# A change to a kernel

A Trainium2 kernel in raw Bass. Each change is traced through the code before it is run; then its result is given, and at the end why.

## The inputs

From the reference program:

~~~python
kernel_name = 'mk_vit_tower_cls_d1_tok_img256_r4_650479'
~~~

The reference program's inputs, by name, type and shape:

~~~text
x: float32 [4, 64, 64, 64]
cls_tok: float32 [1, 1, 64]
L0_tok_conv1_w: float32 [16, 64]
L0_tok_conv1_b: float32 [16]
L0_tok_bn_gamma: float32 [16]
L0_tok_bn_beta: float32 [16]
L0_tok_bn_mean: float32 [16]
L0_tok_bn_var: float32 [16]
L0_tok_conv2_w: float32 [9, 16]
L0_tok_conv2_b: float32 [9]
L0_attn_W_Q: float32 [64, 64]
L0_attn_W_K: float32 [64, 64]
L0_attn_W_V: float32 [64, 64]
L0_ffn_Wg: float32 [64, 8]
L0_ffn_bg: float32 [8]
L0_ffn_W1: float32 [8, 64, 128]
L0_ffn_b1: float32 [8, 128]
L0_ffn_W2: float32 [8, 128, 64]
L0_ffn_b2: float32 [8, 64]
~~~

## The kernel

This version passes the check below.

~~~python
import concourse.bass as bass
from concourse import mybir
from contextlib import ExitStack
F32 = mybir.dt.float32
F32R = mybir.dt.float32r
ACT = mybir.ActivationFunctionType
ALU = mybir.AluOpType
AX = mybir.AxisListType
P = 128
D = 64
NB = 4
IMG = 64
HW = IMG * IMG
SEQ = HW + 1
C = 128
CPT = 4
NT = CPT * C
TURNS = 8
LAST = 2 * TURNS
XW = IMG + 2
E = 8
HID = 128
TAPS = 9
CR = 16
GAMMA = 0.96875
DECAY = GAMMA ** C
LN_EPS = 1e-5
BN_EPS = 1e-5
OFF = -(2.0 ** 100)
K_CONV1, K_CONV2, K_BN, K_CB2, K_SEL, K_HEAD = 0, 32, 160, 165, 166, 168
K_QK, K_WV, K_TABC, K_CAUSAL, K_WG, K_BG, K_ORDER, K_BODY = 0, 256, 384, 640, 768, 776, 784, 792
def build(nc, x, xs, cls, head, bodyk, w1hi, w1lo, w2, b2, tabq, tabk, out):
    ctx = ExitStack()
    with ctx:
        def sb(name, shape, dt=F32):
            return ctx.enter_context(nc.sbuf_tensor(name, shape, dt))
        def sem(name):
            return ctx.enter_context(nc.semaphore(name))
        wdd = nc.dram_tensor("wdd", [2, 2 * TAPS, HW], F32, kind="Internal").ap()
        ident = sb("ident", [P, P])
        head_t = sb("head_t", [P, K_HEAD])
        conv1_t, conv2_t = head_t[:, K_CONV1:K_CONV1 + 2 * CR], head_t[:, K_CONV2:K_CONV2 + P]
        bn_t, cb2_t, selt = head_t[:, K_BN:K_BN + 5], head_t[:, K_CB2:K_CB2 + 1], head_t[:, K_SEL:K_SEL + 2]
        body_t = sb("body_t", [P, K_BODY])
        qk_t, wv_t = body_t[:, K_QK:K_QK + 256], body_t[:, K_WV:K_WV + P]
        tabc_t, causal_t = body_t[:, K_TABC:K_TABC + 2 * C], body_t[:, K_CAUSAL:K_CAUSAL + C]
        wg_raw, bg_t, order_t = (body_t[:, k:k + E] for k in (K_WG, K_BG, K_ORDER))
        bn_s = sb("bn_s", [P, 4])
        neghalf = sb("neghalf", [P, 8])
        warm = sb("warm", [P, 8])
        w1_hi = sb("w1_hi", [P, E * HID], F32R)
        w1_lo = sb("w1_lo", [P, E * HID], F32R)
        w2_t = sb("w2_t", [P, E * D])
        b2_t = sb("b2_t", [P, 2 * P], F32R)
        wg_t = sb("wg_t", [P, 2 * E], F32R)
        tabq_t = sb("tabq_t", [P, HW])
        tabk_t = sb("tabk_t", [P, HW])
        ximg = sb("ximg", [P, HW])
        y_c = sb("y_c", [P, 2, NT])
        wsb = sb("wsb", [P, 2, NT])
        wd = [sb(f"wd{p}", [P, 2, TAPS, IMG]) for p in range(2)]
        xt = [sb(f"xt{i}", [P, CPT, 2, 3, XW]) for i in range(2)]
        prod = sb("prod", [P, TAPS, 8, D])
        h1 = [sb(f"h1_{i}", [P, 8, D]) for i in range(3)]
        h2 = [sb(f"h2_{i}", [P, 8, D]) for i in range(3)]
        xm = [sb(f"xm{i}", [P, 8, D]) for i in range(2)]
        sq = [sb(f"sq{i}", [P, 8, D]) for i in range(2)]
        st = [sb(f"st{i}", [P, 4, 8]) for i in range(2)]
        ztok = [sb(f"ztok{i}", [P, 8, D]) for i in range(2)]
        z_t = sb("z_t", [P, NT])
        q_t = sb("q_t", [P, 2, NT])
        km = sb("km", [P, 2, CPT, 2 * D])
        kd = sb("kd", [P, 2, CPT, 2 * D])
        k_t = sb("k_t", [P, 2, NT])
        prob = sb("prob", [P, 2, CPT, C])
        at_sb = sb("at_sb", [P, NT])
        u_cls = sb("u_cls", [P, D])
        u_car = sb("u_car", [P, 2, D])
        u_in = sb("u_in", [P, CPT, 2, D])
        z2tok = sb("z2tok", [P, 8, D])
        aux = sb("aux", [P, 8, D])
        f1_t = [sb(f"f1_t{i}", [P, 2 * NT], F32R) for i in range(2)]
        f2_t = [sb(f"f2_t{i}", [P, 2 * NT], F32R) for i in range(2)]
        gs = sb("gs", [P, 5, 8, E])
        gm = sb("gm", [P, 2, 8])
        hid = sb("hid", [P, 8, NT])
        y_sb = sb("y_sb", [P, NT])
        o_t = sb("o_t", [P, 8, D])
        w1_raw = hid[:, 0:2, :].rearrange("p a b -> p (a b)")
        w1_aux = hid[:, 2:4, :].rearrange("p a b -> p (a b)")
        w1_tmp = hid[:, 4:6, :].rearrange("p a b -> p (a b)")
        b2_raw, b2_tmp = hid[:, 6, 0:2 * P], hid[:, 7, 0:2 * P]
        zb = [ctx.enter_context(nc.psum_tensor(f"zb{i}", [P, NT], F32)) for i in range(3)]
        yb = ctx.enter_context(nc.psum_tensor("yb", [P, NT], F32))
        mb = ctx.enter_context(nc.psum_tensor("mb", [P, 4, NT], F32))
        ld_cls, ld_head, ld_body, ld_ffn, ld_tabs = (
            sem("ld_cls"), sem("ld_head"), sem("ld_body"), sem("ld_ffn"), sem("ld_tabs"))
        ld_x = [sem(f"ld_x{i}") for i in range(3)]
        ld_xt = [sem(f"ld_xt{i}") for i in range(2)]
        wd_out = [[sem(f"wd_out{p}{r}") for r in range(2)] for p in range(2)]
        ld_wd = [sem(f"ld_wd{p}") for p in range(2)]
        stored_out = sem("stored_out")
        id_steps, pool_steps, vec_steps = sem("id_steps"), sem("pool_steps"), sem("vec_steps")
        guards, bn_scale, bn_bias, ffn_hi, ffn_w = (
            sem("guards"), sem("bn_scale"), sem("bn_bias"), sem("ffn_hi"), sem("ffn_w"))
        conv1_done, relu_done, conv2_done, wd_sb = sem("conv1_done"), sem("relu_done"), sem("conv2_done"), sem("wd_sb")
        tap_mul, pool_sum, first_ps = sem("tap_mul"), sem("pool_sum"), sem("first_ps")
        centred, squared, sumsq, var_eps, rstd, normed = (
            [sem(f"{n}{i}") for i in (1, 2)] for n in ("centred", "squared", "sumsq", "var_eps", "rstd", "normed"))
        zt_ps, z_sb, q_ps, q_sb, k_ps = sem("zt_ps"), sem("z_sb"), sem("q_ps"), sem("q_sb"), sem("k_ps")
        k_mul, k_rot, kt_ps, kt_sb = sem("k_mul"), sem("k_rot"), sem("kt_ps"), sem("kt_sb")
        sc_ps, prob_sb, du_ps, u_done = sem("sc_ps"), sem("prob_sb"), sem("du_ps"), sem("u_done")
        pz_ps, pz_sb, at_ps, h2_done, du_used = sem("pz_ps"), sem("pz_sb"), sem("at_ps"), sem("h2_done"), sem("du_used")
        gt_ps, f1_hi, f1_lo, gate_ps, gate_read = (
            sem("gt_ps"), sem("f1_hi"), sem("f1_lo"), sem("gate_ps"), sem("gate_read"))
        gated, f2_ps, f2_sb = sem("gated"), sem("f2_ps"), sem("f2_sb")
        hid_ps, hid_sb, y_ps, y_ev, yt_ps, o_done = (
            sem("hid_ps"), sem("hid_sb"), sem("y_ps"), sem("y_ev"), sem("yt_ps"), sem("o_done"))
        def upto(t, per, j, first):
            return j if t == 0 else (t - 1) * per + first + j
        def batches(t):
            return 1 if t == 0 else 2
        def chunks(t):
            return 1 if t == 0 else CPT
        def width(t):
            return 1 if t == 0 else 8
        def hidden(f, s):
            return upto(f, 16, s, 8)
        def is_turn(t, first=0):
            return first <= t <= LAST
        def pair(t):
            return (t - 1) // TURNS
        def place(t):
            return (t - 1) % TURNS
        FIRST_PE = 5
        def pool_adds(q):
            return (TAPS - 1) * max(q - 1, 0)
        BODIES = range(-2, LAST + 2)
        block = ctx.enter_context(nc.Block())
        @block.sync
        def _(sp):
            half = HW // 2
            for r in range(2):
                sp.dma_start(ximg[:, r * half:(r + 1) * half], x[0][:, r * half:(r + 1) * half]).then_inc(ld_x[r], 16)
            def load_xt(q):
                if q > 2:
                    sp.wait_ge(tap_mul, 6 * (q - 2))
                c0 = CPT * place(q)
                sp.dma_start(xt[q % 2][:, :, :, :, :], xs[pair(q)][:, c0:c0 + CPT]).then_inc(ld_xt[q % 2], 16)
            def weights(p):
                rows = IMG // 2
                for r in range(2):
                    sp.wait_ge(wd_sb, 2 * p + r + 1)
                    sp.dma_start(wdd[p].rearrange("k (r j s) -> r k j s", r=2, j=4)[r], wsb[0:8 * TAPS, r, :])\
                      .then_inc(wd_out[p][r], 16)
                for r in range(2):
                    sp.wait_ge(wd_out[p][r], 16)
                    for c in range(2):
                        lo = D * c + rows * r
                        sp.dma_start(wd[p][lo:lo + rows, :, :, :].rearrange("h b k w -> h (b k) w"),
                                     wdd[p].rearrange("k (r h w) -> r h k w", r=2, w=IMG)[r]).then_inc(ld_wd[p], 16)
            load_xt(1)
            for dst, src in ((w1_raw, w1hi), (w1_aux, w1lo), (w2_t[:, :], w2), (b2_raw, b2)):
                sp.dma_start(dst, src).then_inc(ld_ffn, 16)
            weights(0)
            sp.wait_ge(conv1_done, 2)
            sp.dma_start(ximg[:, :], x[1]).then_inc(ld_x[2], 16)
            sp.dma_start(tabq_t[:, 0:NT], tabq[:, 0:NT]).then_inc(ld_tabs, 16)
            sp.dma_start(tabk_t[:, 0:NT], tabk[:, 0:NT]).then_inc(ld_tabs, 16)
            load_xt(2)
            sp.dma_start(tabq_t[:, NT:], tabq[:, NT:]).then_inc(ld_tabs, 16)
            sp.dma_start(tabk_t[:, NT:], tabk[:, NT:]).then_inc(ld_tabs, 16)
            load_xt(3)
            weights(1)
            def store_out(f):
                sp.wait_ge(o_done, f + 1)
                if f == 0:
                    sp.dma_start(out[:, 0, :], o_t[0:NB, 0, :]).then_inc(stored_out, 16)
                    return
                for b in range(2):
                    row = 1 + place(f) * NT
                    dst = out[2 * pair(f) + b, row:row + NT, :]
                    sp.dma_start(dst.rearrange("(c p) w -> p c w", p=C),
                                 o_t[:, :, :].rearrange("p (c b) d -> p b c d", b=2)[:, b]).then_inc(stored_out, 16)
            for f in BODIES:
                if is_turn(f - 1):
                    store_out(f - 1)
                if is_turn(f + 6, 4):
                    load_xt(f + 6)
            sp.wait_ge(stored_out, 16 + 32 * LAST)
        @block.gpsimd
        def _(pool):
            pool.memset(ident[:, :], 0.0).then_inc(id_steps, 1)
            pool.memset(aux[:, :, :], 0.0).then_inc(id_steps, 1)
            pool.memset(neghalf[:, :], -0.5).then_inc(id_steps, 1)
            pool.wait_ge(id_steps, 3)
            pool.memset(aux[:, :, 8:10], 1.0).then_inc(guards, 1)
            pool.affine_select(out=ident[:, :], in_=ident[:, :], compare_op=ALU.not_equal, fill=1.0,
                               base=0, pattern=[[-1, P]], channel_multiplier=1).then_inc(guards, 1)
            def rsqrt(i, j):
                w = width(j)
                pool.wait_ge(sumsq[i], j + 1)
                pool.tensor_scalar(st[i][:, 2, 0:w], st[i][:, 1, 0:w], 1.0, LN_EPS, ALU.mult, ALU.add)\
                    .then_inc(var_eps[i], 1)
                pool.wait_ge(var_eps[i], j + 1)
                pool.tensor_tensor(st[i][:, 3, 0:w], st[i][:, 2, 0:w], neghalf[:, 0:w], ALU.pow).then_inc(rstd[i], 1)
            def add(q, a):
                pool.wait_ge(tap_mul, 6 * (q - 1) + 2 * (a // 3) + 2)
                if a > 1:
                    pool.wait_ge(pool_sum, pool_adds(q - 1) + a - 1)
                acc = h1[q % 3][:, :, :]
                pool.tensor_tensor(acc, prod[:, 0] if a == 1 else acc, prod[:, a], ALU.add).then_inc(pool_sum, 1)
            pool.wait_ge(ld_head, 16)
            pool.tensor_scalar(bn_s[:, 0:1], bn_t[:, 4:5], 1.0, BN_EPS, ALU.mult, ALU.add).then_inc(pool_steps, 1)
            pool.wait_ge(pool_steps, 1)
            pool.tensor_tensor(bn_s[:, 1:2], bn_s[:, 0:1], neghalf[:, 0:1], ALU.pow).then_inc(bn_scale, 1)
            rsqrt(0, 0)
            def adds(q, lo, hi):
                if is_turn(q, 2):
                    for a in range(lo, hi):
                        add(q, a)
            rsqrt(0, 1)
            rsqrt(1, 0)
            adds(2, 1, 9)
            rsqrt(0, 2)
            adds(3, 1, 3)
            for f in range(0, LAST + 2):
                n, m, q = f + 1, f + 3, f + 4
                if f == 0:
                    rsqrt(1, 1)
                    adds(3, 3, 9)
                elif is_turn(n):
                    rsqrt(1, n)
                    pool.wait_ge(normed[1], n + 1)
                adds(q, 1, 5)
                if is_turn(m, 1):
                    rsqrt(0, m)
                    pool.wait_ge(normed[0], m + 1)
                adds(q, 5, 9)
        @block.scalar
        def _(act):
            act.dma_start(head_t[:, :], head).then_inc(ld_head, 16)
            act.dma_start(h1[0][:, 0, :], cls.to_broadcast([P, D])).then_inc(ld_cls, 16)
            act.dma_start(body_t[:, :], bodyk).then_inc(ld_body, 16)
            def square(i, j):
                w = width(j)
                act.wait_ge(centred[i], j + 1)
                act.activation(sq[i][:, 0:w, :], xm[i][:, 0:w, :], ACT.Square, scale=0.125).then_inc(squared[i], 1)
            def z_out(t):
                act.wait_ge(zt_ps, t + 1)
                if t == 0:
                    act.activation(z_t[0:D, 0:C], mb[0:D, 1, 0:C], ACT.Copy).then_inc(z_sb, 1)
                else:
                    act.activation(z_t[:, :], mb[:, 1, :], ACT.Copy).then_inc(z_sb, 1)
            def pz_out(t):
                act.wait_ge(pz_ps, t + 1)
                rows, w = D * batches(t), chunks(t) * C
                act.activation(at_sb[0:rows, 0:w], mb[0:rows, 0, 0:w], ACT.Copy).then_inc(pz_sb, 1)
            def kt_out(t, b):
                n = chunks(t) * C
                act.wait_ge(kt_ps, upto(t, 2, b + 1, 1))
                act.activation(k_t[:, b, 0:n], mb[:, b, 0:n], ACT.Copy).then_inc(kt_sb, 1)
            def f1_high(n):
                w = chunks(n) * C
                act.wait_ge(gt_ps, n + 1)
                for b in range(batches(n)):
                    half = slice(D * b, D * b + D)
                    act.activation(f1_t[n % 2][half, b * NT:b * NT + w], mb[half, 3, 0:w], ACT.Copy).then_inc(f1_hi, 1)
            def f2_high(n):
                w = chunks(n) * C
                act.wait_ge(f1_hi, upto(n, 2, batches(n), 1))
                for b in range(batches(n)):
                    cols = slice(b * NT, b * NT + w)
                    act.activation(f2_t[n % 2][0:D, cols], f1_t[n % 2][D * b:D * b + D, cols].bitcast(F32), ACT.Copy)\
                       .then_inc(f2_sb, 1)
            def f2_out(n):
                w = chunks(n) * C
                act.wait_ge(f2_ps, n + 1)
                for b in range(batches(n)):
                    act.activation(f2_t[n % 2][D:2 * D, b * NT:b * NT + w], mb[D * b:D * b + D, 3, 0:w], ACT.Copy)\
                       .then_inc(f2_sb, 1)
            def gelu(f, s):
                w = chunks(f) * C
                act.wait_ge(hid_ps, upto(f, 16, s + 1, 8))
                act.activation(hid[:, s % 8, 0:w], zb[hidden(f, s) % 3][:, 0:w], ACT.Gelu).then_inc(hid_sb, 1)
            def y_out(f):
                w = chunks(f) * C
                act.wait_ge(y_ps, f + 1)
                rows = P if f > 0 else D
                act.activation(y_sb[0:rows, 0:w], yb[0:rows, 0:w], ACT.Copy).then_inc(y_ev, 1)
            def relu(p, r):
                if r == 0:
                    act.wait_ge(bn_bias, 1)
                act.wait_ge(conv1_done, 2 * p + r + 1)
                act.activation(y_c[:, r, :], zb[r][:, :], ACT.Relu, bias=bn_s[:, 2:3], scale=bn_s[:, 1:2])\
                   .then_inc(relu_done, 1)
            def wd_bias(p, r):
                act.wait_ge(conv2_done, 2 * p + r + 1)
                if p:
                    act.wait_ge(wd_out[0][r], 16)
                act.activation(wsb[:, r, :], (yb, zb[2])[r][:, :], ACT.Identity, bias=cb2_t[:, 0:1]).then_inc(wd_sb, 1)
            act.wait_ge(id_steps, 3)
            act.activation(warm[:, :], neghalf[:, :], ACT.Gelu)
            relu(0, 0)
            wd_bias(0, 0)
            square(0, 0)
            relu(0, 1)
            wd_bias(0, 1)
            z_out(0)
            kt_out(0, 0)
            pz_out(0)
            act.wait_ge(ld_ffn, 64)
            act.activation(w1_tmp.bitcast(F32R), w1_aux, ACT.Copy).then_inc(ffn_hi, 1)
            act.activation(w1_hi[:, :], w1_raw, ACT.Copy).then_inc(ffn_hi, 1)
            act.activation(b2_tmp.bitcast(F32R), b2_raw, ACT.Copy).then_inc(ffn_hi, 1)
            act.activation(wg_t[:, 0:E], wg_raw, ACT.Copy).then_inc(ffn_hi, 1)
            square(0, 1)
            square(1, 0)
            z_out(1)
            for r in range(2):
                relu(1, r)
            for r in range(2):
                wd_bias(1, r)
            for f in range(-1, LAST + 2):
                n, t, m = f + 1, f + 2, f + 3
                nb = batches(f)
                def gelus(lo, hi):
                    for s in range(lo, hi):
                        if is_turn(f) and s % 2 < nb:
                            gelu(f, s if nb == 2 else s // 2)
                gelus(0, 2)
                if is_turn(n, 1):
                    square(1, n)
                gelus(2, 8)
                if is_turn(n):
                    f1_high(n)
                gelus(8, 10)
                if is_turn(n):
                    f2_high(n)
                gelus(10, 12)
                if f == 0:
                    f2_out(n)
                if is_turn(t, 1):
                    kt_out(t, 0)
                    kt_out(t, 1)
                gelus(12, 16)
                if is_turn(n) and f != 0:
                    f2_out(n)
                if is_turn(m, 1):
                    square(0, m)
                if is_turn(t, 1):
                    pz_out(t)
                if is_turn(m, 1):
                    z_out(m)
                if is_turn(f):
                    y_out(f)
        @block.tensor
        def _(pe):
            def token_t(i, tok, t):
                if t == 0:
                    return pe.transpose(mb[0:D, i, 0:C], tok[:, 0, :], ident[:, :])
                for c in range(CPT):
                    last = pe.transpose(mb[:, i, c * C:c * C + C],
                                        tok[:, 2 * c:2 * c + 2, :].rearrange("p b d -> p (b d)"), ident[:, :])
                return last
            def z_mm(t):
                pe.wait_ge(normed[0], t + 1)
                if t > 1:
                    pe.wait_ge(prob_sb, upto(t - 1, 2, 2, 1))
                token_t(1, ztok[t % 2], t).then_inc(zt_ps, 1)
            def q_mm(t):
                w = chunks(t) * C
                pe.wait_ge(z_sb, t + 1)
                if t > 0:
                    pe.wait_ge(pz_sb, t)
                for b in range(batches(t)):
                    half = slice(D * b, D * b + D)
                    pe.matmul(mb[:, b, 0:w], qk_t[half, 0:P], z_t[half, 0:w], start=True, stop=True).then_inc(q_ps, 1)
            def k_mm(t):
                pe.wait_ge(q_sb, t + 1)
                for c in range(chunks(t)):
                    cols = slice(c * C, c * C + C)
                    for b in range(batches(t)):
                        half = slice(D * b, D * b + D)
                        last = pe.matmul(mb[:, b, cols], z_t[half, cols], qk_t[half, P:2 * P], start=True, stop=True)
                last.then_inc(k_ps, 1)
            def gt_mm(n):
                pe.wait_ge(normed[1], n + 1)
                pe.wait_ge(h2_done, n + 1)
                token_t(3, z2tok, n).then_inc(gt_ps, 1)
            def gate_mm(n):
                if n == 0:
                    pe.wait_ge(ffn_w, 1)
                pe.wait_ge(f1_lo, upto(n, 2, batches(n), 1))
                if n > 1:
                    pe.wait_ge(o_done, n - 1)
                for b in range(batches(n)):
                    for c in range(chunks(n)):
                        k, col = 2 * c + b, b * NT + c * C
                        last = pe.matmul(mb[:, 2, k * 16:k * 16 + 16], f1_t[n % 2][:, col:col + C], wg_t[:, :],
                                         start=True, stop=True)
                last.then_inc(gate_ps, 1)
            def kt_mm(t, b):
                pe.wait_ge(k_rot, upto(t, 2, b + 1, 1))
                for c in range(chunks(t)):
                    last = pe.transpose(mb[:, b, c * C:c * C + C], kd[:, b, c, :], ident[:, :])
                last.then_inc(kt_ps, 1)
            def score_mm(t, b):
                pe.wait_ge(kt_sb, upto(t, 2, b + 1, 1))
                for c in range(chunks(t)):
                    cols = slice(c * C, c * C + C)
                    last = pe.matmul(mb[:, b, cols], k_t[:, b, cols], q_t[:, b, cols], start=True, stop=True)
                last.then_inc(sc_ps, 1)
            def f2_mm(n):
                pe.wait_ge(gated, n + 1)
                token_t(3, aux, n).then_inc(f2_ps, 1)
            def du_mm(t, n):
                z = ztok[t % 2]
                if t == 0:
                    pe.matmul(mb[:, 2, 0:D], kd[0:1, 0, 0, :], z[0:1, 0, :], start=True, stop=True).then_inc(du_ps, 1)
                    return
                if is_turn(n):
                    pe.wait_ge(gate_read, n + 1)
                for b in range(2):
                    for c in range(CPT):
                        k = CPT * b + c
                        for half in (0, D):
                            last = pe.matmul(mb[half:half + D, 2, k * D:k * D + D], kd[:, b, c, half:half + D],
                                             z[:, 2 * c + b, :], start=True, stop=True)
                last.then_inc(du_ps, 1)
            def pz_mm(t):
                pe.wait_ge(prob_sb, upto(t, 2, batches(t), 1))
                if t > 0:
                    pe.wait_ge(u_done, t)
                for c in range(chunks(t)):
                    cols = slice(c * C, c * C + C)
                    for b in range(batches(t)):
                        last = pe.matmul(mb[D * b:D * b + D, 0, cols], ztok[t % 2][:, 2 * c + b, :], prob[:, b, c, :],
                                         start=True, stop=t == 0)
                    if t > 0:
                        for b in range(2):
                            u = u_car[:, b, :] if c == 0 else u_in[:, c, b, :]
                            last = pe.matmul(mb[D * b:D * b + D, 0, cols], u, q_t[:, b, cols], start=False, stop=True)
                last.then_inc(pz_ps, 1)
            def at_mm(t, n):
                pe.wait_ge(pz_sb, t + 1)
                if is_turn(n):
                    pe.wait_ge(f2_sb, upto(n, 4, 2 * batches(n), 2))
                if t == 0:
                    pe.matmul(mb[:, 3, 0:D], at_sb[0:D, 0:C], wv_t[0:D, 0:D], start=True, stop=True).then_inc(at_ps, 1)
                    return
                for c in range(CPT):
                    cols = slice(c * C, c * C + C)
                    last = pe.matmul(mb[:, 3, cols], at_sb[:, cols], wv_t[:, :], start=True, stop=True)
                last.then_inc(at_ps, 1)
            def w1_mm(f, s):
                nb, w = batches(f), chunks(f) * C
                e, b = s // nb, s % nb
                if e == 0:
                    pe.wait_ge(f2_sb, upto(f, 4, nb + b + 1, 2))
                    pe.wait_ge(f1_lo, upto(f, 2, b + 1, 1))
                if f == 0 and s == 0:
                    pe.wait_ge(relu_done, 4)
                z = zb[hidden(f, s) % 3]
                if f == 0 and s == 2:
                    pe.wait_ge(wd_sb, 4)
                if hidden(f, s) > 2:
                    pe.wait_ge(hid_sb, hidden(f, s) - 2)
                cols, we = slice(b * NT, b * NT + w), slice(e * HID, e * HID + HID)
                pe.matmul(z[:, 0:w], w1_hi[:, we], f1_t[f % 2][:, cols], start=True, stop=False)
                pe.matmul(z[:, 0:w], w1_lo[:, we], f2_t[f % 2][:, cols], start=False, stop=True)\
                  .then_inc(hid_ps, 1)
            def w2_mm(f, e):
                nb, w = batches(f), chunks(f) * C
                y = yb
                if e == 0:
                    if f == 0:
                        pe.wait_ge(wd_sb, 4)
                    else:
                        pe.wait_ge(y_ev, f)
                    for b in range(nb):
                        rows = P if nb == 2 else D
                        pe.matmul(y[0:rows, 0:w], b2_t[:, b * P:b * P + rows], f2_t[f % 2][:, b * NT:b * NT + w],
                                  start=b == 0, stop=False)
                pe.wait_ge(hid_sb, upto(f, 16, nb * e + nb, 8))
                for b in range(nb):
                    last = pe.matmul(y[D * b:D * b + D, 0:w], w2_t[:, e * D:e * D + D], hid[:, (nb * e + b) % 8, 0:w],
                                     start=False, stop=e == E - 1)
                if e == E - 1:
                    last.then_inc(y_ps, 1)
            def yt_mm(f):
                pe.wait_ge(y_ev, f + 1)
                if f > 0:
                    pe.wait_ge(o_done, f)
                if f + 1 <= LAST:
                    pe.wait_ge(du_used, min(f + 3, LAST + 1))
                if f == 0:
                    pe.transpose(mb[:, 2, 0:D], y_sb[0:D, 0:C], ident[0:D, 0:D]).then_inc(yt_ps, 1)
                    return
                for c in range(CPT):
                    last = pe.transpose(mb[:, 2, c * C:c * C + C], y_sb[:, c * C:c * C + C], ident[:, :])
                last.then_inc(yt_ps, 1)
            def conv1_mm(p, r):
                pe.wait_ge(ld_x[2 if p else r], 16)
                for j in range(4):
                    lo = (4 * r + j) * NT
                    last = pe.matmul(zb[r][32 * j:32 * j + 32, :], conv1_t, ximg[:, lo:lo + NT],
                                     start=True, stop=True)
                last.then_inc(conv1_done, 1)
            def conv2_mm(p, r):
                pe.wait_ge(relu_done, 2 * p + r + 1)
                pe.matmul((yb, zb[2])[r][:, :], conv2_t, y_c[:, r, :], start=True, stop=True).then_inc(conv2_done, 1)
            def first_mm():
                for k in range(FIRST_PE):
                    if k % 3 == 0:
                        pe.wait_ge(tap_mul, 2 * (k // 3) + 2)
                    last = pe.matmul(mb[:, 2, :], ident[:, :], prod[:, k].rearrange("p c d -> p (c d)"),
                                     start=k == 0, stop=k == FIRST_PE - 1)
                last.then_inc(first_ps, 1)
            pe.wait_ge(ld_head, 16)
            for r in range(2):
                conv1_mm(0, r)
                conv2_mm(0, r)
            pe.wait_ge(guards, 2)
            z_mm(0)
            pe.wait_ge(ld_body, 16)
            q_mm(0)
            k_mm(0)
            kt_mm(0, 0)
            score_mm(0, 0)
            du_mm(0, -1)
            pz_mm(0)
            at_mm(0, -1)
            pe.wait_ge(du_used, 1)
            first_mm()
            z_mm(1)
            for r in range(2):
                conv1_mm(1, r)
            for r in range(2):
                conv2_mm(1, r)
            for f in range(-1, LAST + 2):
                n, t, m = f + 1, f + 2, f + 3
                nb = batches(f)
                def w1(lo, hi):
                    for s in range(lo, hi):
                        if is_turn(f) and s % 2 < nb:
                            w1_mm(f, s if nb == 2 else s // 2)
                def w2(e):
                    if is_turn(f):
                        w2_mm(f, e)
                w1(0, 4)
                if is_turn(f - 1):
                    yt_mm(f - 1)
                if is_turn(t, 1):
                    q_mm(t)
                w1(4, 8)
                w2(0)
                w2(1)
                if is_turn(n):
                    gt_mm(n)
                if is_turn(t, 1):
                    k_mm(t)
                w1(8, 12)
                if is_turn(n):
                    gate_mm(n)
                w2(2)
                w2(3)
                if f == 0:
                    f2_mm(n)
                if is_turn(t, 1):
                    kt_mm(t, 0)
                    kt_mm(t, 1)
                w1(12, 16)
                if is_turn(t, 1):
                    score_mm(t, 0)
                    score_mm(t, 1)
                w2(4)
                w2(5)
                if is_turn(t, 1):
                    du_mm(t, n)
                if is_turn(n) and f != 0:
                    f2_mm(n)
                w2(6)
                if is_turn(t, 1):
                    pz_mm(t)
                if f == -1:
                    at_mm(t, n)
                if is_turn(m, 1):
                    z_mm(m)
                w2(7)
                if is_turn(t, 2):
                    at_mm(t, n)
        @block.vector
        def _(dve):
            made = [0]
            def step(ins):
                ins.then_inc(vec_steps, 1)
                made[0] += 1
            def settled():
                dve.wait_ge(vec_steps, made[0])
            def bc(stat, w):
                return stat[:, 0:w].unsqueeze(2).broadcast_to([P, w, D])
            def norm_centre(i, src, j):
                w = width(j)
                step(dve.tensor_reduce(st[i][:, 0, 0:w], src[:, 0:w, :], AX.X, ALU.add))
                settled()
                dve.scalar_tensor_tensor(xm[i][:, 0:w, :], bc(st[i][:, 0, :], w), -1.0 / D, src[:, 0:w, :],
                                         ALU.mult, ALU.add).then_inc(centred[i], 1)
            def norm_sum(i, j):
                w = width(j)
                dve.wait_ge(squared[i], j + 1)
                dve.tensor_reduce(st[i][:, 1, 0:w], sq[i][:, 0:w, :], AX.X, ALU.add).then_inc(sumsq[i], 1)
            def norm_scale(i, j, z):
                w = width(j)
                dve.wait_ge(rstd[i], j + 1)
                dve.wait_ge(centred[i], j + 1)
                dve.tensor_tensor(z[:, 0:w, :], xm[i][:, 0:w, :], bc(st[i][:, 3, :], w), ALU.mult)\
                   .then_inc(normed[i], 1)
            def mul(q, i):
                di, b = i // 2, i % 2
                if i == 0:
                    dve.wait_ge(ld_xt[q % 2], 16 * ((q + 1) // 2))
                    if q in (1, TURNS + 1):
                        dve.wait_ge(ld_wd[pair(q)], 64)
                if q > 1 and b == 0:
                    if q == 2:
                        dve.wait_ge(first_ps, 1)
                    else:
                        dve.wait_ge(pool_sum, pool_adds(q - 2) + 3 * di + 2)
                at = xt[q % 2][:, :, b, di, :]
                win = bass.AP(at.tensor, at.offset, [at.ap[0], [1, 3], [6 * XW, CPT], [1, IMG]])
                w = wd[pair(q)][:, b, 3 * di:3 * di + 3, :].unsqueeze(2).broadcast_to([P, 3, CPT, IMG])
                dst = prod[:, 3 * di:3 * di + 3].rearrange("p k (c b) d -> p b k c d", b=2)[:, b]
                dve.tensor_tensor(dst, win, w, ALU.mult).then_inc(tap_mul, 1)
            def first_sum():
                last = prod[:, TAPS - 1]
                dve.wait_ge(tap_mul, 6)
                for k in range(FIRST_PE, TAPS - 1):
                    step(dve.tensor_tensor(last, last, prod[:, k], ALU.add))
                    settled()
                dve.wait_ge(first_ps, 1)
                step(dve.tensor_tensor(h1[1][:, :, :], last, mb[:, 2, :].rearrange("p (c d) -> p c d", d=D), ALU.add))
                settled()
            def f1_low(n):
                w = chunks(n) * C
                for b in range(batches(n)):
                    dve.wait_ge(f1_hi, upto(n, 2, b + 1, 1))
                    half, other = slice(D * b, D * b + D), slice(D - D * b, 2 * D - D * b)
                    cols = slice(b * NT, b * NT + w)
                    dve.tensor_tensor(f1_t[n % 2][other, cols], mb[half, 3, 0:w],
                                      f1_t[n % 2][half, cols].bitcast(F32), ALU.subtract).then_inc(f1_lo, 1)
            def q_rot(t):
                nb, w = batches(t), chunks(t) * C
                dve.wait_ge(q_ps, upto(t, 2, nb, 1))
                tab = tabc_t[:, 0:C] if t == 0 else tabq_t[:, place(t) * NT:place(t) * NT + NT]
                dve.tensor_tensor(q_t[:, 0:nb, 0:w], mb[:, 0:nb, 0:w], tab.unsqueeze(1).broadcast_to([P, nb, w]),
                                  ALU.mult).then_inc(q_sb, 1)
            def k_rotate(t):
                nb, n = batches(t), chunks(t)
                dve.wait_ge(k_ps, t + 1)
                kp = mb[:, 0:nb, 0:n * C]
                tab = tabc_t[:, C:2 * C] if t == 0 else tabk_t[:, place(t) * NT:place(t) * NT + NT]
                dve.tensor_tensor(km[:, 0:nb, 0:n, :].rearrange("p b c k -> p b (c k)"), kp,
                                  tab.unsqueeze(1).broadcast_to([P, nb, n * C]), ALU.mult).then_inc(k_mul, 1)
            def k_double(t, b):
                n = chunks(t)
                dve.wait_ge(k_mul, t + 1)
                src = km[:, b, 0:n, :]
                dst = kd[:, b, 0:n, :].rearrange("p c (r d) -> p c r d", r=2)
                one = src[:, :, 0:D].unsqueeze(2).broadcast_to([P, n, 2, D])
                two = src[:, :, D:2 * D].unsqueeze(2).broadcast_to([P, n, 2, D])
                dve.tensor_tensor(dst, one, two, ALU.add).then_inc(k_rot, 1)
            def probs(t, b):
                n = chunks(t)
                dve.wait_ge(sc_ps, upto(t, 2, b + 1, 1))
                mask = causal_t if t > 0 else ident
                dve.tensor_tensor(prob[:, b, 0:n, :],
                                  mb[:, b, 0:n * C].rearrange("p (c k) -> p c k", k=C),
                                  mask[:, 0:C].unsqueeze(1).broadcast_to([P, n, C]), ALU.mult).then_inc(prob_sb, 1)
            du = mb[:, 2, :].rearrange("p (b c d) -> p c b d", b=2, c=CPT)
            def states(t):
                if t > 0 and place(t) == 0:
                    for b in range(2):
                        step(dve.tensor_copy(u_car[:, b, :], u_cls[:, :]))
                    settled()
                dve.wait_ge(du_ps, t + 1)
                if t > 0:
                    dve.wait_ge(du_used, t)
                if t == 0:
                    dve.tensor_scalar(u_cls[:, :], mb[:, 2, 0:D], GAMMA, None, ALU.mult).then_inc(du_used, 1)
                    return
                for c in range(CPT - 1):
                    prev = u_car[:, :, :] if c == 0 else u_in[:, c, :, :]
                    ins = dve.scalar_tensor_tensor(u_in[:, c + 1, :, :], prev, DECAY, du[:, c], ALU.mult, ALU.add)
                    if c == CPT - 2:
                        ins.then_inc(u_done, 1)
                    else:
                        step(ins)
                        settled()
            def attended(t):
                dve.wait_ge(at_ps, t + 1)
                w = width(t)
                dve.tensor_tensor(h2[t % 3][:, 0:w, :], h1[t % 3][:, 0:w, :],
                                  mb[:, 3, 0:w * D].rearrange("p (c d) -> p c d", d=D), ALU.add).then_inc(h2_done, 1)
                if t > 0:
                    dve.wait_ge(u_done, t)
                    dve.scalar_tensor_tensor(u_car[:, :, :], u_in[:, CPT - 1, :, :], DECAY, du[:, CPT - 1],
                                             ALU.mult, ALU.add).then_inc(du_used, 1)
            def gates(t):
                n = width(t)
                dve.wait_ge(gate_ps, t + 1)
                ps = mb[:, 2, 0:n * 16].rearrange("p (c e) -> p c e", e=16)
                g, ge, left, one1, one2 = (gs[:, i, 0:n, :] for i in range(5))
                best, pick = gm[:, 0, 0:n], gm[:, 1, 0:n]
                def wide(a):
                    return a.unsqueeze(2).broadcast_to([P, n, E])
                step(dve.tensor_tensor(g, ps[:, :, 0:E], bg_t.unsqueeze(1).broadcast_to([P, n, E]), ALU.add))
                settled()
                dve.tensor_tensor(g, g, ps[:, :, E:2 * E], ALU.add).then_inc(gate_read, 1)
                dve.wait_ge(gate_read, t + 1)
                for one in (one1, one2):
                    step(dve.tensor_reduce(best, g, AX.X, ALU.max))
                    settled()
                    step(dve.tensor_tensor(ge, g, wide(best), ALU.is_ge))
                    settled()
                    step(dve.tensor_tensor(ge, ge, order_t.unsqueeze(1).broadcast_to([P, n, E]), ALU.mult))
                    settled()
                    step(dve.tensor_reduce(pick, ge, AX.X, ALU.max))
                    settled()
                    step(dve.tensor_tensor(one, ge, wide(pick), ALU.is_equal))
                    settled()
                    if one is one1:
                        step(dve.scalar_tensor_tensor(g, one, -3.0e38, g, ALU.mult, ALU.add))
                        settled()
                step(dve.tensor_tensor(left, one1, one2, ALU.add))
                settled()
                if t > 0:
                    dve.wait_ge(f2_ps, t)
                step(dve.tensor_scalar(aux[:, 0:n, 0:E], left, -1.0, 1.0, ALU.mult, ALU.add))
                step(dve.tensor_copy(aux[:, 0:n, 10:18], left))
                dve.tensor_copy(aux[:, 0:n, 18:26], left).then_inc(gated, 1)
            def finish(f):
                w = width(f)
                if f > 0:
                    dve.wait_ge(stored_out, 32 * f - 16)
                dve.wait_ge(yt_ps, f + 1)
                dve.tensor_tensor(o_t[:, 0:w, :], h2[f % 3][:, 0:w, :],
                                  mb[:, 2, 0:w * D].rearrange("p (c d) -> p c d", d=D), ALU.add).then_inc(o_done, 1)
            def bn_fold():
                dve.wait_ge(ld_head, 16)
                dve.wait_ge(bn_scale, 1)
                step(dve.tensor_tensor(bn_s[:, 1:2], bn_s[:, 1:2], bn_t[:, 1:2], ALU.mult))
                step(dve.tensor_tensor(bn_s[:, 3:4], bn_t[:, 0:1], bn_t[:, 3:4], ALU.subtract))
                settled()
                dve.scalar_tensor_tensor(bn_s[:, 2:3], bn_s[:, 3:4], bn_s[:, 1:2], bn_t[:, 2:3], ALU.mult, ALU.add)\
                   .then_inc(bn_bias, 1)
            def ffn_weights():
                dve.wait_ge(ffn_hi, 4)
                step(dve.scalar_tensor_tensor(w1_lo[:, :], w1_tmp, selt[:, 0:1], w1_aux, ALU.mult, ALU.add))
                step(dve.scalar_tensor_tensor(b2_t[:, :], b2_tmp, selt[:, 1:2], b2_raw, ALU.mult, ALU.add))
                step(dve.tensor_tensor(wg_t[:, E:2 * E], wg_raw, wg_t[:, 0:E].bitcast(F32), ALU.subtract))
                settled()
                dve.memset(u_in[:, 0, :, :], 0.0).then_inc(ffn_w, 1)
            bn_fold()
            dve.wait_ge(ld_cls, 16)
            norm_centre(0, h1[0], 0)
            norm_sum(0, 0)
            norm_scale(0, 0, ztok[0])
            dve.wait_ge(ld_body, 16)
            q_rot(0)
            k_rotate(0)
            k_double(0, 0)
            probs(0, 0)
            states(0)
            attended(0)
            for i in range(6):
                mul(1, i)
            first_sum()
            norm_centre(0, h1[1], 1)
            dve.wait_ge(h2_done, 1)
            norm_centre(1, h2[0], 0)
            norm_sum(0, 1)
            norm_sum(1, 0)
            norm_scale(0, 1, ztok[1])
            norm_scale(1, 0, z2tok)
            for i in range(4):
                mul(2, i)
            dve.wait_ge(ld_tabs, 32)
            q_rot(1)
            for i in range(4, 6):
                mul(2, i)
            f1_low(0)
            k_rotate(1)
            k_double(1, 0)
            k_double(1, 1)
            ffn_weights()
            gates(0)
            probs(1, 0)
            probs(1, 1)
            states(1)
            dve.wait_ge(pool_sum, pool_adds(2))
            norm_centre(0, h1[2], 2)
            for i in range(2):
                mul(3, i)
            norm_sum(0, 2)
            attended(1)
            for f in range(0, LAST + 2):
                n, t, m, q = f + 1, f + 2, f + 3, f + 4
                def muls(lo, hi):
                    if is_turn(q, 1):
                        for i in range(lo, hi):
                            mul(q, i)
                def keys():
                    if is_turn(t, 1):
                        k_rotate(t)
                        k_double(t, 0)
                        k_double(t, 1)
                if is_turn(n):
                    dve.wait_ge(h2_done, n + 1)
                    norm_centre(1, h2[n % 3], n)
                if f == 0:
                    norm_scale(0, 2, ztok[0])
                if is_turn(f - 1):
                    finish(f - 1)
                if is_turn(n):
                    norm_sum(1, n)
                if t == 2:
                    dve.wait_ge(ld_tabs, 64)
                if is_turn(t, 1):
                    q_rot(t)
                if is_turn(n):
                    dve.wait_ge(gt_ps, n)
                    norm_scale(1, n, z2tok)
                if f == 0:
                    for i in range(2, 6):
                        mul(3, i)
                muls(0, 3)
                if is_turn(n):
                    f1_low(n)
                if f != 0:
                    keys()
                if is_turn(n):
                    gates(n)
                if f == 0:
                    keys()
                muls(3, 4)
                if is_turn(m, 1):
                    dve.wait_ge(pool_sum, pool_adds(m))
                    norm_centre(0, h1[m % 3], m)
                if is_turn(t, 1):
                    probs(t, 0)
                    probs(t, 1)
                if is_turn(m, 1):
                    norm_sum(0, m)
                if is_turn(t, 1):
                    states(t)
                if is_turn(m, 1):
                    norm_scale(0, m, ztok[m % 2])
                muls(4, 6)
                if is_turn(t, 1):
                    attended(t)
def kernel(x, cls_tok, L0_tok_conv1_w, L0_tok_conv1_b, L0_tok_bn_gamma, L0_tok_bn_beta, L0_tok_bn_mean,
           L0_tok_bn_var, L0_tok_conv2_w, L0_tok_conv2_b, L0_attn_W_Q, L0_attn_W_K, L0_attn_W_V, L0_ffn_Wg,
           L0_ffn_bg, L0_ffn_W1, L0_ffn_b1, L0_ffn_W2, L0_ffn_b2):
    import numpy as np
    import concourse.bacc as bacc
    from concourse.bass_utils import run_bass_kernel_spmd
    f = np.float32
    def arr(a):
        return np.ascontiguousarray(a)
    xa = arr(x)
    padded = np.zeros((NB, 64, IMG + 2, XW), f)
    padded[:, :, 1:-1, 1:-1] = xa
    xs = np.stack([padded[:, :, di:di + IMG] for di in range(3)], axis=3)
    xs = xs.reshape(2, 2, 32, 2, IMG, 3, XW).transpose(0, 3, 4, 2, 1, 5, 6)
    w1c, w2c = arr(L0_tok_conv1_w), arr(L0_tok_conv2_w)
    head = np.zeros((P, K_HEAD), f)
    conv1 = np.zeros((2, 64, 2, CR), f)
    conv2 = np.zeros((4, 2, CR, P), f)
    for b in range(2):
        conv1[b, :, b, :] = w1c.T
        for j in range(4):
            for k in range(TAPS):
                conv2[j, b, :, 4 * (TAPS * b + k) + j] = w2c[k]
    head[:, K_CONV1:K_CONV1 + 2 * CR] = conv1.reshape(P, 2 * CR)
    head[:, K_CONV2:K_CONV2 + P] = conv2.reshape(P, P)
    for i, v in enumerate((L0_tok_conv1_b, L0_tok_bn_gamma, L0_tok_bn_beta, L0_tok_bn_mean, L0_tok_bn_var)):
        head[:, K_BN + i] = np.tile(arr(v), 8)
    head[0:8 * TAPS, K_CB2] = np.tile(np.repeat(arr(L0_tok_conv2_b), 4), 2)
    head[0:64, K_SEL] = -1
    head[73, K_SEL] = -1
    head[82:90, K_SEL + 1] = -1
    body = np.zeros((P, K_BODY), f)
    swap = np.arange(D) ^ 1
    wq, wk, wv = arr(L0_attn_W_Q), arr(L0_attn_W_K), arr(L0_attn_W_V)
    one = np.concatenate([wq, wq[:, swap], wk, wk[:, swap]], axis=1)
    body[:, K_QK:K_QK + 256] = np.concatenate([one, one], axis=0)
    for b in range(2):
        body[D * b:D * b + D, K_WV + D * b:K_WV + D * b + D] = wv
    w1 = arr(L0_ffn_W1).transpose(1, 0, 2).reshape(D, E * HID)
    w1hi = np.concatenate([w1, w1], axis=0)
    w1lo = np.zeros((P, E, HID), f)
    w1lo[0:64] = w1.reshape(D, E, HID)
    for e in range(E):
        w1lo[64 + e, e] = OFF
    w1lo[72:74] = arr(L0_ffn_b1)[None]
    w1lo = w1lo.reshape(P, E * HID)
    w2 = arr(arr(L0_ffn_W2).transpose(1, 0, 2).reshape(HID, E * D))
    b2 = np.zeros((P, 2 * P), f)
    for lo in (74, 82):
        b2[lo:lo + 8, 0:D] = arr(L0_ffn_b2)
        b2[lo:lo + 8, P + D:2 * P] = arr(L0_ffn_b2)
    body[:, K_WG:K_WG + E] = np.concatenate([arr(L0_ffn_Wg)] * 2, axis=0)
    body[:, K_BG:K_BG + E] = arr(L0_ffn_bg)[None]
    body[:, K_ORDER:K_ORDER + E] = np.arange(E, 0, -1, dtype=f)[None]
    half = np.arange(0, D, 2, dtype=f)
    inv = (f(1.0) / np.power(f(10000.0), half / f(D))).astype(f)
    pos = np.arange(1, SEQ, dtype=f)
    ang = (pos[:, None] * inv[None, :]).astype(f).astype(np.float64)
    base = ((half + f(0.4 * D)) / f(1.4 * D)).astype(np.float64)
    scale = base[None, :] ** (pos[:, None].astype(np.float64) / 512.0)
    local = (np.arange(HW) % C).astype(np.float64)
    sign = np.where(np.arange(D) % 2 == 0, -1.0, 1.0)
    cos = np.repeat(np.cos(ang), 2, axis=1)
    sin = np.repeat(np.sin(ang), 2, axis=1) * sign
    scale = np.repeat(scale, 2, axis=1)
    q_dec = (GAMMA ** local)[:, None]
    k_dec = (GAMMA ** (C - local))[:, None]
    tabq = arr(np.concatenate([cos * scale * q_dec, sin * scale * q_dec], axis=1).T.astype(f))
    tk = np.concatenate([cos / scale * k_dec, sin / scale * k_dec], axis=1).astype(f)
    tabk = arr(tk.reshape(HW // C, C, 2 * D).transpose(1, 0, 2).reshape(P, HW))
    body[0:64, K_TABC:K_TABC + C] = 1
    body[:, K_TABC + C:K_TABC + C + D] = 1
    m = np.arange(C)
    body[:, K_CAUSAL:K_CAUSAL + C] = np.where(m[:, None] <= m[None, :], GAMMA ** float(-C), 0.0)
    arrays = {
        "x": xa.reshape(2, P, HW), "xs": arr(xs).reshape(2, P, 32, 2, 3, XW), "cls": arr(cls_tok).reshape(1, D),
        "head": head, "bodyk": body, "w1hi": arr(w1hi), "w1lo": w1lo, "w2": w2, "b2": b2,
        "tabq": tabq, "tabk": tabk,
    }
    nc = bacc.Bacc("TRN2", target_bir_lowering=False, num_devices=1)
    aps = {n: nc.dram_tensor(n, a.shape, F32, kind="ExternalInput").ap() for n, a in arrays.items()}
    out = nc.dram_tensor("out", (NB, SEQ, D), F32, kind="ExternalOutput").ap()
    build(nc, out=out, **aps)
    r = run_bass_kernel_spmd(nc, [arrays], core_ids=[0])
    return r.results[0]["out"]
~~~

## The check

Each version is built for the chip and then run in the instruction-level simulator with its race detector on. The run must end, and the outputs must be finite and agree with the reference within bounds. A version can fail by a data race, a semaphore race, a deadlock, NaN or inf, wrong values, a read of memory that it has not written, or a refusal by the build. The simulator fills memory that was never written with NaN and refuses most reads of bytes that still belong to an earlier tile.

## Change 1, to the kernel above

~~~diff
--- before.py
+++ after.py
@@ -64,8 +64,8 @@
         h1 = [sb(f"h1_{i}", [P, 8, D]) for i in range(3)]
         h2 = [sb(f"h2_{i}", [P, 8, D]) for i in range(3)]
         xm = [sb(f"xm{i}", [P, 8, D]) for i in range(2)]
-        sq = [sb(f"sq{i}", [P, 8, D]) for i in range(2)]
-        st = [sb(f"st{i}", [P, 4, 8]) for i in range(2)]
+        sq = [sb(f"sq{i}", [P, 8, D + 1]) for i in range(2)]
+        st = [sb(f"st{i}", [P, 3, 8]) for i in range(2)]
         ztok = [sb(f"ztok{i}", [P, 8, D]) for i in range(2)]
         z_t = sb("z_t", [P, NT])
         q_t = sb("q_t", [P, 2, NT])
@@ -105,8 +105,8 @@
             sem("guards"), sem("bn_scale"), sem("bn_bias"), sem("ffn_hi"), sem("ffn_w"))
         conv1_done, relu_done, conv2_done, wd_sb = sem("conv1_done"), sem("relu_done"), sem("conv2_done"), sem("wd_sb")
         tap_mul, pool_sum, first_ps = sem("tap_mul"), sem("pool_sum"), sem("first_ps")
-        centred, squared, sumsq, var_eps, rstd, normed = (
-            [sem(f"{n}{i}") for i in (1, 2)] for n in ("centred", "squared", "sumsq", "var_eps", "rstd", "normed"))
+        centred, squared, sumsq, rstd, normed = (
+            [sem(f"{n}{i}") for i in (1, 2)] for n in ("centred", "squared", "sumsq", "rstd", "normed"))
         zt_ps, z_sb, q_ps, q_sb, k_ps = sem("zt_ps"), sem("z_sb"), sem("q_ps"), sem("q_sb"), sem("k_ps")
         k_mul, k_rot, kt_ps, kt_sb = sem("k_mul"), sem("k_rot"), sem("kt_ps"), sem("kt_sb")
         sc_ps, prob_sb, du_ps, u_done = sem("sc_ps"), sem("prob_sb"), sem("du_ps"), sem("u_done")
@@ -193,6 +193,8 @@
             pool.memset(ident[:, :], 0.0).then_inc(id_steps, 1)
             pool.memset(aux[:, :, :], 0.0).then_inc(id_steps, 1)
             pool.memset(neghalf[:, :], -0.5).then_inc(id_steps, 1)
+            for i in range(2):
+                pool.memset(sq[i][:, :, D:D + 1], LN_EPS).then_inc(guards, 1)
             pool.wait_ge(id_steps, 3)
             pool.memset(aux[:, :, 8:10], 1.0).then_inc(guards, 1)
             pool.affine_select(out=ident[:, :], in_=ident[:, :], compare_op=ALU.not_equal, fill=1.0,
@@ -200,10 +202,7 @@
             def rsqrt(i, j):
                 w = width(j)
                 pool.wait_ge(sumsq[i], j + 1)
-                pool.tensor_scalar(st[i][:, 2, 0:w], st[i][:, 1, 0:w], 1.0, LN_EPS, ALU.mult, ALU.add)\
-                    .then_inc(var_eps[i], 1)
-                pool.wait_ge(var_eps[i], j + 1)
-                pool.tensor_tensor(st[i][:, 3, 0:w], st[i][:, 2, 0:w], neghalf[:, 0:w], ALU.pow).then_inc(rstd[i], 1)
+                pool.tensor_tensor(st[i][:, 2, 0:w], st[i][:, 1, 0:w], neghalf[:, 0:w], ALU.pow).then_inc(rstd[i], 1)
             def add(q, a):
                 pool.wait_ge(tap_mul, 6 * (q - 1) + 2 * (a // 3) + 2)
                 if a > 1:
@@ -245,7 +244,7 @@
             def square(i, j):
                 w = width(j)
                 act.wait_ge(centred[i], j + 1)
-                act.activation(sq[i][:, 0:w, :], xm[i][:, 0:w, :], ACT.Square, scale=0.125).then_inc(squared[i], 1)
+                act.activation(sq[i][:, 0:w, 0:D], xm[i][:, 0:w, :], ACT.Square, scale=0.125).then_inc(squared[i], 1)
             def z_out(t):
                 act.wait_ge(zt_ps, t + 1)
                 if t == 0:
@@ -521,7 +520,7 @@
             for r in range(2):
                 conv1_mm(0, r)
                 conv2_mm(0, r)
-            pe.wait_ge(guards, 2)
+            pe.wait_ge(guards, 4)
             z_mm(0)
             pe.wait_ge(ld_body, 16)
             q_mm(0)
@@ -614,7 +613,7 @@
                 w = width(j)
                 dve.wait_ge(rstd[i], j + 1)
                 dve.wait_ge(centred[i], j + 1)
-                dve.tensor_tensor(z[:, 0:w, :], xm[i][:, 0:w, :], bc(st[i][:, 3, :], w), ALU.mult)\
+                dve.tensor_tensor(z[:, 0:w, :], xm[i][:, 0:w, :], bc(st[i][:, 2, :], w), ALU.mult)\
                    .then_inc(normed[i], 1)
             def mul(q, i):
                 di, b = i // 2, i % 2
@@ -762,6 +761,7 @@
                 settled()
                 dve.memset(u_in[:, 0, :, :], 0.0).then_inc(ffn_w, 1)
             bn_fold()
+            dve.wait_ge(guards, 4)
             dve.wait_ge(ld_cls, 16)
             norm_centre(0, h1[0], 0)
             norm_sum(0, 0)
~~~

### Trace

1. The diff, hunk by hunk.
 - Allocation: `sq[i]` goes from [P, 8, 64] to [P, 8, 65], and `st[i]` from [P, 4, 8] to [P, 3, 8].
 - Semaphores: the two `var_eps` semaphores disappear.
 - GpSimd prologue: two memsets of `sq[i][:, :, D:D + 1]` to `LN_EPS`, each incrementing `guards`.
 - `rsqrt`: the eps `tensor_scalar` and its wait go. The pow now reads `st` row 1 and writes row 2.
 - `square`: output narrowed to columns 0:D.
 - TensorE: `guards` threshold 2 to 4.
 - `norm_scale`: reads `st` row 2 instead of row 3.
 - VectorE: adds `dve.wait_ge(guards, 4)` after `bn_fold()`.

2. Space. The fp32 words per partition before the change are as follows.
 - Constants and weights: 128+168+792+4+8+8 = 1108, then 1024+1024+512+256+16 = 2832, giving 3940.
 - Tables and image 8192+4096 give 16228; `y_c` and `wsb` give 18276; `wd` 2304 gives 20580; `xt` 3168 gives 23748; `prod` 4608 gives 28356; `h1` and `h2` 3072 give 31428; `xm` and `sq` 2048 give 33476.
 - From `st` to `o_t`: 64+1024+512+1024+1024+1024+1024+1024+512+64+128+512+512+512+2048+2048+320+16+4096+512+512 = 18512.
 - The total is 51988 words, or 207952 bytes.
 The Trainium skill's SBUF page gives about 208 KiB usable, so the margin is about 4,900 bytes. After the change each `sq` is 2080 bytes (+32) and each `st` is 96 bytes (-32). The total is again 207952 bytes, and both new sizes are multiples of 32. Space is unchanged.

3. Stale names and rows. Is `var_eps` or `st` row 3 used anywhere else? `norm_centre` uses row 0, `norm_sum` writes row 1, the new pow reads row 1 and writes row 2, and `norm_scale` reads `st[i][:, 2, :]`. The tuple of five names matches the five strings in the generator. No index reaches row 3 of a three-row tile.

4. Arithmetic. `square` writes (0.125·x)² = x²/64 in 64 columns. `norm_sum` is unchanged text: `dve.tensor_reduce(st[i][:, 1, 0:w], sq[i][:, 0:w, :], AX.X, ALU.add)`. With the new shape, `:` covers 65 elements: 64 squares plus 1e-5. Row 1 is therefore variance + eps, and the pow with -0.5 gives the reciprocal root. The old code computed sum·1.0 + eps, the same quantity apart from rounding. Shapes agree: the activation has [P, w, 64] on both sides, and the reduce takes [P, w, 65] to [P, w].

5. Is column 64 always written before it is read? The memset covers all eight groups and all 128 partitions of both buffers. VectorE waits `guards >= 4` before `norm_centre(0, h1[0], 0)`, hence before every `norm_sum` of either `i`. The increments are sq[0], sq[1], the aux columns and `affine_select`: exactly four in total, so 4 means all have completed. That settles the initialization. At the last turn, j = 16, nothing has overwritten the column, because `square` stops at D and no other line writes `sq`.

6. Could ScalarE's write into `sq` collide with the memset? The bytes are disjoint: for w=1 `square` writes elements 0..63, and the memset writes 64, 129, and so on. There is order as well: `square` waits `centred[i]`, which VectorE raises only after its `guards` wait. Even a test on whole address ranges would find an order.

7. Semaphore semantics and deadlock. The new memsets precede `pool.wait_ge(id_steps, 3)`, and `id_steps` is still raised only by ident, aux and neghalf, so ScalarE's `id_steps` wait keeps its meaning. On GpSimd everything up to `affine_select` depends only on its own increments. `guards` thus reaches 4 without VectorE or TensorE, and neither new threshold can close a cycle. TensorE still gets ident and the aux columns, since 4 is the full count; a threshold left at 2 could have been met by the `sq` memsets.

8. The removed wait in `rsqrt`. `var_eps` ordered row 2's write against the pow's read of it; that intermediate is gone. The pow's operands are row 1, covered by `pool.wait_ge(sumsq[i], j + 1)`, and neghalf, covered by `id_steps >= 3`. The cross-core hazard on the Trainium skill's GPSIMD page does not arise either: the pow takes its statistic from VectorE through a semaphore, and neghalf through one too.

9. Row 1 reuse: can `norm_sum(i, j)` overwrite row 1 while the pow of j-1 reads it? `rstd[i]` is now raised by the very instruction that reads row 1. VectorE waits `rstd[i] >= j` in `norm_scale(i, j-1)`.
 - Prologue: `norm_scale(0, 0, ...)` precedes `norm_sum(0, 1)`, and `norm_scale(0, 1, ...)` precedes `norm_sum(0, 2)`.
 - f=0: `norm_scale(0, 2, ztok[0])` precedes `norm_sum(0, 3)`, and `norm_scale(1, 0, z2tok)` precedes `norm_sum(1, 1)`.
 - Middle, f=7: the scale of m=10 stands after the sum of 10 and before the sum of 11 at f=8.
 - Last: f=13 gives m=16, and f=15 gives n=16, in the same pattern.
 The read has completed each time.

10. Row 2 reuse: can the pow of j overwrite row 2 while `norm_scale(i, j-1)` reads it? The pow waits `sumsq[i] >= j+1`, raised by a `norm_sum` issued on VectorE after that scale. The Trainium skill says a VectorE op does not start until the previous one's pipeline has emptied. In the main loop GpSimd also waits `normed[1] >= n+1` and `normed[0] >= m+1` after each `rsqrt`, so from the second loop trip the read's own completion is awaited directly. Row 3 formerly stood under the same waits, and dropping the intermediate removed none of them.

11. Reuse of `sq` columns 0:D. `square(i, j)` waits `centred[i] >= j+1`. That centre follows, on VectorE, a `norm_scale(i, j-1)` that waited `rstd[i]`, which depends on `sumsq` of j-1, the completion of the old read. For j=1, `norm_centre(0, h1[1], 1)` follows `norm_scale(0, 0, ...)`, so the chain holds there too.

12. Operand rules. The new memsets are fp32 SBUF writes on GpSimd with a step of 65 elements and 4-byte aligned starts. The pow uses the op, engine and memory of the old one. The reduce stays fp32 in SBUF. Nothing in the diff touches PSUM.

13. Weighing. No fault was found. The riskiest new access is the reduce reading column 64, written by another engine; `dve.wait_ge(guards, 4)`, placed before the first centre, closes it. The version is expected to finish with matching values.

Verdict before the run: it passes the check (chance of passing: 95 in 100).

### Result

The version passed the check. It also gave the right result on a Trainium2 chip.

## Why change 1 passed

A near version was refused by the build:

~~~text
AssertionError: tensor_scalar on nc.gpsimd: op0=add and op1=pow must each be one of bypass, add, subtract, mult, max, min, is_equal, is_gt, is_ge, is_le, is_lt, the Pool engine's TENSOR_SCALAR op set (neuron-cc: NCC_IXCG966 "Instruction engine check failed (Pool)"; a bit-vector op pair is a Vector-engine-only form there, NCC_IBIR766). not_equal and the bit-vector ops run on nc.vector.tensor_scalar; divide, pow, mod and abs_max on neither engine's tensor_scalar
  line 942, in kernel: build(nc, out=out, **aps)
  line 191, in build: @block.gpsimd
  line 215, in _: rsqrt(0, 0)
  line 203, in rsqrt: pool.tensor_scalar(st[i][:, 3, 0:w], st[i][:, 1, 0:w], LN_EPS, -0.5, ALU.add, ALU.pow)\
~~~

From that version to this one (the hunks that bear on the fault; 2 others are left out):

~~~diff
--- before.py
+++ after.py
@@ -65,6 +65,6 @@
         h2 = [sb(f"h2_{i}", [P, 8, D]) for i in range(3)]
         xm = [sb(f"xm{i}", [P, 8, D]) for i in range(2)]
-        sq = [sb(f"sq{i}", [P, 8, D]) for i in range(2)]
-        st = [sb(f"st{i}", [P, 4, 8]) for i in range(2)]
+        sq = [sb(f"sq{i}", [P, 8, D + 1]) for i in range(2)]
+        st = [sb(f"st{i}", [P, 3, 8]) for i in range(2)]
         ztok = [sb(f"ztok{i}", [P, 8, D]) for i in range(2)]
         z_t = sb("z_t", [P, NT])
@@ -194,4 +194,6 @@
             pool.memset(aux[:, :, :], 0.0).then_inc(id_steps, 1)
             pool.memset(neghalf[:, :], -0.5).then_inc(id_steps, 1)
+            for i in range(2):
+                pool.memset(sq[i][:, :, D:D + 1], LN_EPS).then_inc(guards, 1)
             pool.wait_ge(id_steps, 3)
             pool.memset(aux[:, :, 8:10], 1.0).then_inc(guards, 1)
@@ -201,6 +203,5 @@
                 w = width(j)
                 pool.wait_ge(sumsq[i], j + 1)
-                pool.tensor_scalar(st[i][:, 3, 0:w], st[i][:, 1, 0:w], LN_EPS, -0.5, ALU.add, ALU.pow)\
-                    .then_inc(rstd[i], 1)
+                pool.tensor_tensor(st[i][:, 2, 0:w], st[i][:, 1, 0:w], neghalf[:, 0:w], ALU.pow).then_inc(rstd[i], 1)
             def add(q, a):
                 pool.wait_ge(tap_mul, 6 * (q - 1) + 2 * (a // 3) + 2)
@@ -244,5 +245,5 @@
                 w = width(j)
                 act.wait_ge(centred[i], j + 1)
-                act.activation(sq[i][:, 0:w, :], xm[i][:, 0:w, :], ACT.Square, scale=0.125).then_inc(squared[i], 1)
+                act.activation(sq[i][:, 0:w, 0:D], xm[i][:, 0:w, :], ACT.Square, scale=0.125).then_inc(squared[i], 1)
             def z_out(t):
                 act.wait_ge(zt_ps, t + 1)
@@ -520,5 +521,5 @@
                 conv1_mm(0, r)
                 conv2_mm(0, r)
-            pe.wait_ge(guards, 2)
+            pe.wait_ge(guards, 4)
             z_mm(0)
             pe.wait_ge(ld_body, 16)
@@ -761,4 +762,5 @@
                 dve.memset(u_in[:, 0, :, :], 0.0).then_inc(ffn_w, 1)
             bn_fold()
+            dve.wait_ge(guards, 4)
             dve.wait_ge(ld_cls, 16)
             norm_centre(0, h1[0], 0)
~~~

The change removes a GpSimd instruction whose only job was to add epsilon. The near version tried this by fusing, with `LN_EPS, -0.5, ALU.add, ALU.pow` in one `pool.tensor_scalar`. The build refused it: the message lists the Pool `tensor_scalar` op set, and `pow` is absent. That rule comes from the message. This version keeps `pow` in `pool.tensor_tensor` against `neghalf`, a form the starting kernel already used.

Epsilon must then enter elsewhere. `pool.memset(sq[i][:, :, D:D + 1], LN_EPS)` fills a 65th column, and the reduce over `sq[i][:, 0:w, :]` adds it to 64 values of x²/64. `square` writes only `0:D`, so the column survives every turn.

The easiest place to break is the first reduce, which reads a column GpSimd wrote. `dve.wait_ge(guards, 4)` stands before it, and `guards` has exactly four increments: two `sq` memsets, the `aux` columns and `affine_select`. TensorE's threshold rose to 4 as well, since the two new increments alone could satisfy the old 2; a version without either wait was not run.

The trace in hindsight. The forecast was right. Steps 4, 5 and 7 decided it: the 65-element sum, the initialised column and the full count of `guards`. The space sum recounts to 207952 bytes.

Step 10 is false twice. "from the second loop trip" fails for the second norm: on GpSimd `normed[1]` is first awaited after `rsqrt(1, 2)` at f=1, so it directly guards a pow only from f=2, the third trip. Its claim that a VectorE op "does not start until the previous one's pipeline has emptied" drops the page's warning that an op not held starts earlier. The row is safe in code: `f1_low(1)` at f=0 waits `f1_hi`, which follows `gt_ps` and `normed[1]`, before `norm_sum(1, 2)`. The earlier pows are ordered in the same way, by `f1_low(0)` for the second norm and by `q_rot(0)` to `q_rot(2)` for the first.

To carry over. When a constant is folded into a reduction through an extra column, check that every later writer leaves the column alone and that each reader waits for a count of the semaphore shared by the initialisers that covers the ones it needs. Check a fused op pair against the engine's op set for that instruction: on Pool, `pow` is refused in `tensor_scalar` though `tensor_tensor` takes it.
